# A change to a kernel

A Trainium2 kernel in Tile for eight cores. Each change is traced through the code before it is run; then its result is given, and at the end why.

## The inputs

From the reference program:

~~~python
kernel_name = 'mk_recurrent_d1_jaxref_r2_8f5a67'
_drawn_inputs = setup_float32
def setup_float32(seed: int=0):
    np.random.seed(seed)
    _w = jnp.asarray
    def _L0_attn_setup():
        import jax, jax.numpy as jnp
        import numpy as np
        from jax import lax
        B, S, H = (8, 2048, 512)
        key = jax.random.key(0)
        ks = jax.random.split(key, 9)
        x = jax.random.normal(ks[0], (B, S, H), dtype=jnp.float32)
        time_decay = jax.random.normal(ks[1], (H,), dtype=jnp.float32) * 0.01
        time_mix_k = jnp.ones((H,), dtype=jnp.float32) * 0.5
        time_mix_v = jnp.ones((H,), dtype=jnp.float32) * 0.5
        time_mix_r = jnp.ones((H,), dtype=jnp.float32) * 0.5
        sc = 1.0 / np.sqrt(H)
        Wk = jax.random.uniform(ks[2], (H, H), jnp.float32, -sc, sc)
        Wv = jax.random.uniform(ks[3], (H, H), jnp.float32, -sc, sc)
        Wr = jax.random.uniform(ks[4], (H, H), jnp.float32, -sc, sc)
        Wo = jax.random.uniform(ks[5], (H, H), jnp.float32, -sc, sc)
        return {'x': x, 'time_decay': time_decay, 'time_mix_k': time_mix_k, 'time_mix_v': time_mix_v, 'time_mix_r': time_mix_r, 'Wk': Wk, 'Wv': Wv, 'Wr': Wr, 'Wo': Wo}
    _L0_attn_in = _L0_attn_setup()
    def _L0_ffn_setup():
        import jax, jax.numpy as jnp
        import numpy as np
        INT8_MAX = 127.0
        def _absmax_scale(x, axes):
            amax = jnp.max(jnp.abs(x), axis=axes, keepdims=True)
            return jnp.maximum(amax, 1e-12) / INT8_MAX
        key = jax.random.key(0)
        k1, k2 = jax.random.split(key)
        lhs = jax.random.normal(k1, (4, 4096, 512), dtype=jnp.float32)
        rhs = jax.random.normal(k2, (512, 512), dtype=jnp.float32)
        return {'lhs': lhs, 'rhs': rhs}
    _L0_ffn_in = _L0_ffn_setup()
    _d = {'L0_attn_x': _L0_attn_in['x'], 'L0_attn_time_decay': _L0_attn_in['time_decay'], 'L0_attn_time_mix_k': _L0_attn_in['time_mix_k'], 'L0_attn_time_mix_v': _L0_attn_in['time_mix_v'], 'L0_attn_time_mix_r': _L0_attn_in['time_mix_r'], 'L0_attn_Wk': _L0_attn_in['Wk'], 'L0_attn_Wv': _L0_attn_in['Wv'], 'L0_attn_Wr': _L0_attn_in['Wr'], 'L0_attn_Wo': _L0_attn_in['Wo'], 'L0_ffn_rhs': _L0_ffn_in['rhs']}
    _x0 = _d['L0_attn_x']
    _d['L0_attn_x'] = jax.random.normal(jax.random.fold_in(jax.random.key(0), 1), (8, 2048, 512), dtype=_x0.dtype)
    del _x0
    return _d
def setup_float32(seed=0):
    import zlib
    import numpy as np
    out = dict(_drawn_inputs(seed))
    spreads = {'L0_attn_time_mix_k': (0.5, 0.2),
     'L0_attn_time_mix_v': (0.5, 0.2),
     'L0_attn_time_mix_r': (0.5, 0.2)}
    factors = {'L0_attn_time_decay': 8.0}
    for name, (base, spread) in spreads.items():
        noise = np.random.default_rng([zlib.crc32(name.encode()), seed]).standard_normal(out[name].shape)
        drawn = base * np.exp(spread * noise) if base else spread * noise
        out[name] = jnp.asarray(drawn.astype(out[name].dtype))
    for name, factor in factors.items():
        out[name] = (out[name] * factor).astype(out[name].dtype)
    return out
def setup_inputs():
    return {k: jnp.asarray(v).astype(jnp.bfloat16) for k, v in setup_float32(0).items()}
~~~

## The kernel

This version passes the check below.

~~~python
from concourse import mybir
import concourse.bass as bass
from concourse.masks import make_identity
from concourse.libnrt import PhysicalAddress
from concourse.replica_groups import get_dma_mask_from_physical, logical_to_physical_core_id
A = mybir.AluOpType
AF = mybir.ActivationFunctionType
AX = mybir.AxisListType
BF, F16, F32 = mybir.dt.bfloat16, mybir.dt.float16, mybir.dt.float32
POOL, SP = mybir.EngineType.Pool, mybir.EngineType.SP
MAGIC = 1536.0
GROUPS = [(0, 2), (2, 2), (4, 4), (8, 4), (12, 4)]
def input_shard_spec():
    return {"L0_attn_x": (("core_a", "core_b", "hbm"), None, None)}
def kernel(tc, ins, outs):
    nc = tc.nc
    V, S, G, T = nc.vector, nc.scalar, nc.gpsimd, nc.tensor
    out = outs[0]
    x_d = ins["L0_attn_x"]
    with tc.sbuf_pool(name="const", bufs=1) as cp, tc.sbuf_pool(name="xp", bufs=1) as xp, \
            tc.sbuf_pool(name="wk", bufs=2) as wk, \
            tc.psum_pool(name="pt", bufs=2) as pt, tc.psum_pool(name="pm", bufs=3) as pm:
        wp_cm = tc.sbuf_pool(name="prep", bufs=1)
        wp = wp_cm.__enter__()
        xs = {}
        for g, (t0, n) in enumerate(GROUPS):
            xs[g] = xp.tile([128, n, 512], BF, name=f"x{g}")
        def load_x(eng, g, a, b):
            t0 = GROUPS[g][0]
            eng.dma_start(out=xs[g][:, a:b, :], in_=x_d[0, (t0 + a) * 128:(t0 + b) * 128, :].rearrange("(t p) c -> p t c", p=128))
        vec = cp.tile([12, 128], BF, name="vec")
        wn = {}
        def load_w(eng, k, nm):
            w = wp.tile([128, 4, 512], BF, name=f"w{k}")
            eng.dma_start(out=w[:], in_=ins[nm][:, :].rearrange("(b p) c -> p b c", p=128))
            wn[k] = w
        load_x(nc.sync, 0, 0, 1)
        load_w(nc.scalar, "q", "L0_ffn_rhs")
        load_x(nc.sync, 0, 1, 2)
        load_w(nc.sync, "r", "L0_attn_Wr")
        load_w(nc.scalar, "o", "L0_attn_Wo")
        load_w(nc.sync, "v", "L0_attn_Wv")
        for i, nm in enumerate(("L0_attn_time_decay", "L0_attn_time_mix_v", "L0_attn_time_mix_r")):
            nc.gpsimd.dma_start(out=vec[4 * i:4 * i + 4, :], in_=ins[nm][:].rearrange("(b p) -> b p", p=128))
        for g in range(1, len(GROUPS)):
            load_x(nc.sync, g, 0, GROUPS[g][1])
        idh = cp.tile([128, 128], F16, name="idh")
        make_identity(nc, idh[:])
        idb = cp.tile([128, 128], BF, name="idb")
        V.tensor_copy(idb[:], idh[:])
        magic = cp.tile([128, 1], F32, name="magic")
        V.memset(magic[:], MAGIC)
        mhalf = cp.tile([128, 4], F32, name="mhalf")
        V.memset(mhalf[:], -0.5)
        pv = pt.tile([128, 12], BF, name="pv", tag="tp")
        T.transpose(pv[:], vec[:], idb[:12, :12])
        dec = cp.tile([128, 4], F32, name="dec")
        e1 = cp.tile([128, 4], F32, name="e1")
        S.activation(e1[:], pv[:, 0:4], AF.Exp)
        S.activation(dec[:], e1[:], AF.Exp, scale=-1.0)
        tm = cp.tile([128, 8], F32, name="tm")
        V.tensor_copy(tm[:], pv[:, 4:12])
        tn = cp.tile([128, 8], F32, name="tn")
        V.tensor_scalar(tn[:], tm[:], -1.0, 1.0, op0=A.mult, op1=A.add)
        qT, vin, rin, sts, lss, hold = {}, {}, {}, {}, {}, {}
        def stage_a1(g):
            n = GROUPS[g][1]
            x = xs[g]
            mv = wk.tile([128, 4, 2], F32, name="mv")
            for t in range(n):
                bs = wk.tile([128, 6], F32, name="bs", bufs=4)
                V.bn_stats(bs[:], x[:, t, :])
                V.bn_aggr(mv[:, t, :], bs[:])
            ve = wk.tile([128, 4], F32, name="ve")
            V.tensor_scalar(ve[:, :n], mv[:, :n, 1], 1e-5, None, op0=A.add)
            rstd = wk.tile([128, 4], F32, name="rstd")
            G.tensor_tensor(rstd[:, :n], ve[:, :n], mhalf[:, :n], op=A.pow)
            xn = wk.tile([128, 4, 512], F16, name="xn")
            nb = wk.tile([128, 4], F32, name="nb")
            V.scalar_tensor_tensor(nb[:, :n], mv[:, :n, 0], -1.0, rstd[:, :n], op0=A.mult, op1=A.mult)
            for t in range(n):
                if g == 0:
                    V.tensor_scalar(xn[:, t, :], x[:, t, :], rstd[:, t:t + 1], nb[:, t:t + 1], op0=A.mult, op1=A.add)
                else:
                    G.tensor_scalar(xn[:, t, :], x[:, t, :], rstd[:, t:t + 1], nb[:, t:t + 1], op0=A.mult, op1=A.add)
            am = wk.tile([128, 4], F32, name="am")
            V.tensor_reduce(am[:, :n], xn[:, :n, :], axis=AX.X, op=A.max, apply_absolute_value=True)
            ls = wk.tile([128, 4], F32, name="ls", bufs=4)
            V.tensor_scalar(ls[:, :n], am[:, :n], 1e-12, 1.0 / 127.0, op0=A.max, op1=A.mult)
            lss[g] = ls
            c = wk.tile([128, 4], F32, name="c")
            V.reciprocal(c[:, :n], ls[:, :n])
            q = wk.tile([128, 4, 512], F16, name="q", bufs=1)
            for t in range(n):
                if g == 0:
                    V.tensor_scalar(q[:, t, :], xn[:, t, :], c[:, t:t + 1], magic[:, 0:1], op0=A.mult, op1=A.add)
                else:
                    G.tensor_scalar(q[:, t, :], xn[:, t, :], c[:, t:t + 1], magic[:, 0:1], op0=A.mult, op1=A.add)
            hold[g] = (xn, q)
        def stage_a2(g):
            n = GROUPS[g][1]
            N = n * 128
            xn, q = hold.pop(g)
            tvx = wk.tile([128, 4, 512], F16, name="tvx")
            trx = wk.tile([128, 4, 512], F16, name="trx")
            st = wk.tile([128, 4, 514], F16, name="st")
            sts[g] = st
            if g == 0:
                V.memset(st[:, :, 1:2], 0.0)
            else:
                pn = GROUPS[g - 1][1] * 128
                V.tensor_copy(st[:, :, 1:2], sts[g - 1][:, :, 1 + pn:2 + pn])
            vi = wk.tile([128, 4, 512], F16, name="vi", bufs=1)
            ri = wk.tile([128, 4, 512], F16, name="ri", bufs=1)
            for hp in range(2):
                ps = pt.tile([128, 2, 512], F16, name="ps", tag="tp")
                for h in range(2):
                    hb = 2 * hp + h
                    for t in range(n):
                        T.transpose(ps[:, h, t * 128:(t + 1) * 128], xn[:, t, hb * 128:(hb + 1) * 128], idh[:])
                for h in range(2):
                    hb = 2 * hp + h
                    init = 0.0 if g == 0 else sts[g - 1][:, hb, 1 + pn:2 + pn]
                    V.tensor_tensor_scan(st[:, hb, 2:2 + N], dec[:, hb:hb + 1].to_broadcast([128, N]), ps[:, h, :N], init, op0=A.mult, op1=A.add)
                    S.activation(tvx[:, hb, :N], ps[:, h, :N], AF.Copy, scale=tm[:, hb:hb + 1])
                    S.activation(trx[:, hb, :N], ps[:, h, :N], AF.Copy, scale=tm[:, 4 + hb:5 + hb])
            qt = wk.tile([128, 4, 512], F16, name="qt")
            for hp in range(2):
                ps = pt.tile([128, 2, 512], F16, name="ps", tag="tp")
                for h in range(2):
                    hb = 2 * hp + h
                    for t in range(n):
                        T.transpose(ps[:, h, t * 128:(t + 1) * 128], q[:, t, hb * 128:(hb + 1) * 128], idh[:])
                S.activation(qt[:, 2 * hp:2 * hp + 2, :N], ps[:, :, :N], AF.Copy, bias=-MAGIC)
            qT[g] = qt
            for (dst, k) in ((ri, 4), (vi, 0)):
                for hb in range(4):
                    if g == 0:
                        V.tensor_scalar(dst[:, hb, :N], st[:, hb, 1:1 + N], tn[:, k + hb:k + hb + 1], 1.0, op0=A.mult, op1=A.mult)
                    else:
                        G.tensor_scalar(dst[:, hb, :N], st[:, hb, 1:1 + N], tn[:, k + hb:k + hb + 1], 1.0, op0=A.mult, op1=A.mult)
            V.tensor_tensor(trx[:, :, :N], ri[:, :, :N], trx[:, :, :N], op=A.add)
            V.tensor_tensor(tvx[:, :, :N], vi[:, :, :N], tvx[:, :, :N], op=A.add)
            vin[g], rin[g] = tvx, trx
        WrT = cp.tile([128, 4, 512], BF, name="WrT")
        WoT = wp.tile([128, 4, 512], BF, name="WoT")
        Gm = cp.tile([128, 4, 512], BF, name="Gm")
        Wq = cp.tile([128, 4, 512], BF, name="Wq")
        def transpose_w(src, dst, idn, dt=BF):
            for hp in range(2):
                ps = pm.tile([128, 2, 512], dt, name="mm")
                for h in range(2):
                    hb = 2 * hp + h
                    for ob in range(4):
                        T.transpose(ps[:, h, ob * 128:(ob + 1) * 128], src[:, ob, hb * 128:(hb + 1) * 128], idn[:])
                dst(hp, ps)
        def to(w):
            return lambda hp, ps: S.copy(w[:, 2 * hp:2 * hp + 2, :], ps[:])
        def prep():
            ra = cp.tile([128, 4], F32, name="ra")
            rc = cp.tile([128, 4], F32, name="rc")
            rsc = cp.tile([128, 4], F32, name="rsc")
            rq = wp.tile([128, 4, 512], F16, name="rq")
            rd = wp.tile([128, 4, 512], BF, name="rd")
            def quant(hp, ps):
                sl = slice(2 * hp, 2 * hp + 2)
                V.tensor_reduce(ra[:, sl], ps[:], axis=AX.X, op=A.max, apply_absolute_value=True)
                V.tensor_scalar(rsc[:, sl], ra[:, sl], 1e-12, 1.0 / 127.0, op0=A.max, op1=A.mult)
                V.reciprocal(rc[:, sl], rsc[:, sl])
                for h in range(2):
                    ob = 2 * hp + h
                    S.activation(rq[:, ob, :], ps[:, h, :], AF.Identity, bias=magic[:], scale=rc[:, ob:ob + 1])
                    V.tensor_scalar(rd[:, ob, :], rq[:, ob, :], -MAGIC, rsc[:, ob:ob + 1], op0=A.add, op1=A.mult)
            transpose_w(wn["q"], quant, idb)
            transpose_w(wn["r"], to(WrT), idb)
            transpose_w(rd, to(Wq), idb)
        def prep2():
            transpose_w(wn["o"], to(WoT), idb)
            for hp in range(2):
                ps = pm.tile([128, 2, 512], F32, name="mm")
                for h in range(2):
                    hb = 2 * hp + h
                    for jb in range(4):
                        T.matmul(ps[:, h, :], lhsT=wn["v"][:, jb, hb * 128:(hb + 1) * 128], rhs=WoT[:, jb, :], start=(jb == 0), stop=(jb == 3))
                S.activation(Gm[:, 2 * hp:2 * hp + 2, :], ps[:], AF.Copy, scale=0.5)
        outs_sb = {}
        def mm(src, w, tl):
            ps = pm.tile([128, 2, 512], F32, name="mm")
            for i in range(2):
                t = tl + i
                for hb in range(4):
                    T.matmul(ps[:, i, :], lhsT=src[:, hb, t * 128:(t + 1) * 128], rhs=w[:, hb, :], start=(hb == 0), stop=(hb == 3))
            return ps
        def stage_b(g, pr):
            t0 = 2 * pr
            pa = mm(qT[g], Wq, t0)
            gg = wk.tile([128, 2, 512], BF, name="gg")
            for i in range(2):
                S.activation(gg[:, i, :], pa[:, i, :], AF.Silu, scale=lss[g][:, t0 + i:t0 + i + 1])
            pr_ = mm(rin[g], WrT, t0)
            th = wk.tile([128, 2, 512], BF, name="th")
            S.activation(th[:], pr_[:], AF.Tanh, scale=0.5)
            pv_ = mm(vin[g], Gm, t0)
            t1 = wk.tile([128, 2, 512], BF, name="t1")
            V.scalar_tensor_tensor(t1[:], th[:], 1.0, pv_[:], op0=A.add, op1=A.mult)
            V.tensor_tensor(t1[:], t1[:], gg[:], op=A.mult)
            o = xs[g][:, t0:t0 + 2, :]
            G.tensor_tensor(o, t1[:], o, op=A.add)
            return o
        stage_a1(0)
        prep()
        stage_a2(0)
        prep2()
        wp_cm.__exit__(None, None, None)
        with tc.sbuf_pool(name="land", bufs=1, reuse_waits="tile") as lp:
            land = [lp.tile([128, 7, 2, 512], BF, name=f"l{k}") for k in range(8)]
            with tc.collective(replica_groups=[list(range(8))], shared_outs=[t[:] for t in land], sems=8) as cc:
                def send(k, o):
                    for arm in tc.SwitchCoreId([POOL, SP], n=128):
                        rank = arm.logical % 8
                        base = arm.logical - rank
                        phys = [logical_to_physical_core_id(base + r, arm.node_id_4) for r in range(8)]
                        dst = PhysicalAddress.from_phys(phys[0] % 128, node_id=arm.node_id_4)
                        masks = {r: get_dma_mask_from_physical(phys[r], phys[0]) for r in range(1, 8)}
                        rows = slice(k * 256, (k + 1) * 256)
                        if rank:
                            cc.remote_dma(land[k][:, rank - 1, :, :], o, remote_sem=cc.sems[k], pid=dst.pnc, routing_id=dst.rid, dma_engine_mask=masks[rank])
                        else:
                            if k == 0:
                                cc.wait_entry_barrier(synchronizes=[])
                            nc.sync.dma_start(out=out[0, rows, :].rearrange("(t p) c -> p t c", p=128), in_=o)
                            cc.wait_inc(cc.sems[k], sum(m.bit_count() for m in masks.values()), acquire=[land[k][:]])
                            for r in range(7):
                                nc.sync.dma_start(out=out[r + 1, rows, :].rearrange("(t p) c -> p t c", p=128), in_=land[k][:, r, :, :])
                k = 0
                stage_a1(1)
                for g in range(len(GROUPS)):
                    if g + 1 < len(GROUPS):
                        stage_a2(g + 1)
                    if g + 2 < len(GROUPS):
                        stage_a1(g + 2)
                    for pr in range(GROUPS[g][1] // 2):
                        o = stage_b(g, pr)
                        send(k, o)
                        k += 1
~~~

## The check

Each version is built for the chip and then run in the instruction-level simulator with its race detector on. The run must end, and the outputs must be finite and agree with the reference within bounds. A version can fail by a data race, a semaphore race, a deadlock, NaN or inf, wrong values, a read of memory that it has not written, or a refusal by the build. The simulator fills memory that was never written with NaN and refuses most reads of bytes that still belong to an earlier tile. Tile gives a tile its slot at its first write; tiles of one tag take their slots in the order in which the code first writes them, while other ready work may be reordered; a deadlock over slots is found when the kernel is built. The race detector takes semaphore waits and drains, with what follows from them, as order. Queue order serves between TensorE's matmuls and transposes, except in the row-tile case below; on another engine it does not order a compute instruction's write after an earlier compute instruction's read, whatever the distance. It also counts as data races, when nothing orders them, two engines on one PSUM bank and 32-partition quadrant, reads included; two matmuls from different row tiles of one tiling mode into one bank and quadrant; and two Pool instructions in which different Q7 cores both read or both write the same 16 partitions, the cores being counted from each operand's start partition. A wait on an engine's compute instruction covers its earlier compute instructions. Most reads of SBUF or PSUM bytes last written under another tensor's name are refused, padding included.

## Change 1, to the kernel above

~~~diff
--- before.py
+++ after.py
@@ -9,6 +9,7 @@
 BF, F16, F32 = mybir.dt.bfloat16, mybir.dt.float16, mybir.dt.float32
 POOL, SP = mybir.EngineType.Pool, mybir.EngineType.SP
 MAGIC = 1536.0
+EPS = 2.0 ** -20
 GROUPS = [(0, 2), (2, 2), (4, 4), (8, 4), (12, 4)]
 def input_shard_spec():
     return {"L0_attn_x": (("core_a", "core_b", "hbm"), None, None)}
@@ -60,8 +61,19 @@
         S.activation(dec[:], e1[:], AF.Exp, scale=-1.0)
         tm = cp.tile([128, 8], F32, name="tm")
         V.tensor_copy(tm[:], pv[:, 4:12])
-        tn = cp.tile([128, 8], F32, name="tn")
-        V.tensor_scalar(tn[:], tm[:], -1.0, 1.0, op0=A.mult, op1=A.add)
+        sm = cp.tile([128, 8], F32, name="sm")
+        G.tensor_scalar(sm[:], tm[:], 0.0, EPS, op0=A.abs_max, op1=A.is_lt)
+        ta = cp.tile([128, 8], F32, name="ta")
+        V.scalar_tensor_tensor(ta[:], sm[:], 2.0 * EPS, tm[:], op0=A.mult, op1=A.add)
+        ti = cp.tile([128, 8], F32, name="ti")
+        V.reciprocal(ti[:], ta[:])
+        rho = cp.tile([128, 8], F32, name="rho")
+        V.tensor_scalar(rho[:], tm[:], -1.0, 1.0, op0=A.mult, op1=A.add)
+        V.tensor_tensor(rho[:], rho[:], ti[:], op=A.mult)
+        V.tensor_tensor(rho[:, 0:4], rho[:, 0:4], dec[:], op=A.subtract)
+        V.tensor_tensor(rho[:, 4:8], rho[:, 4:8], dec[:], op=A.subtract)
+        th2 = cp.tile([128, 4], F32, name="th2")
+        V.tensor_scalar(th2[:], ta[:, 0:4], 0.5, None, op0=A.mult)
         qT, vin, rin, sts, lss, hold = {}, {}, {}, {}, {}, {}
         def stage_a1(g):
             n = GROUPS[g][1]
@@ -101,8 +113,6 @@
             n = GROUPS[g][1]
             N = n * 128
             xn, q = hold.pop(g)
-            tvx = wk.tile([128, 4, 512], F16, name="tvx")
-            trx = wk.tile([128, 4, 512], F16, name="trx")
             st = wk.tile([128, 4, 514], F16, name="st")
             sts[g] = st
             if g == 0:
@@ -110,8 +120,8 @@
             else:
                 pn = GROUPS[g - 1][1] * 128
                 V.tensor_copy(st[:, :, 1:2], sts[g - 1][:, :, 1 + pn:2 + pn])
-            vi = wk.tile([128, 4, 512], F16, name="vi", bufs=1)
-            ri = wk.tile([128, 4, 512], F16, name="ri", bufs=1)
+            vi = wk.tile([128, 4, 512], BF, name="vi")
+            ri = wk.tile([128, 4, 512], BF, name="ri")
             for hp in range(2):
                 ps = pt.tile([128, 2, 512], F16, name="ps", tag="tp")
                 for h in range(2):
@@ -122,8 +132,6 @@
                     hb = 2 * hp + h
                     init = 0.0 if g == 0 else sts[g - 1][:, hb, 1 + pn:2 + pn]
                     V.tensor_tensor_scan(st[:, hb, 2:2 + N], dec[:, hb:hb + 1].to_broadcast([128, N]), ps[:, h, :N], init, op0=A.mult, op1=A.add)
-                    S.activation(tvx[:, hb, :N], ps[:, h, :N], AF.Copy, scale=tm[:, hb:hb + 1])
-                    S.activation(trx[:, hb, :N], ps[:, h, :N], AF.Copy, scale=tm[:, 4 + hb:5 + hb])
             qt = wk.tile([128, 4, 512], F16, name="qt")
             for hp in range(2):
                 ps = pt.tile([128, 2, 512], F16, name="ps", tag="tp")
@@ -135,13 +143,10 @@
             qT[g] = qt
             for (dst, k) in ((ri, 4), (vi, 0)):
                 for hb in range(4):
-                    if g == 0:
-                        V.tensor_scalar(dst[:, hb, :N], st[:, hb, 1:1 + N], tn[:, k + hb:k + hb + 1], 1.0, op0=A.mult, op1=A.mult)
-                    else:
-                        G.tensor_scalar(dst[:, hb, :N], st[:, hb, 1:1 + N], tn[:, k + hb:k + hb + 1], 1.0, op0=A.mult, op1=A.mult)
-            V.tensor_tensor(trx[:, :, :N], ri[:, :, :N], trx[:, :, :N], op=A.add)
-            V.tensor_tensor(tvx[:, :, :N], vi[:, :, :N], tvx[:, :, :N], op=A.add)
-            vin[g], rin[g] = tvx, trx
+                    eng = V if g == 0 or k == 0 else G
+                    eng.tensor_scalar(dst[:, hb, :N], st[:, hb, 1:1 + N], rho[:, k + hb:k + hb + 1], 1.0, op0=A.mult, op1=A.mult)
+                V.tensor_tensor(dst[:, :, :N], dst[:, :, :N], st[:, :, 2:2 + N], op=A.add)
+            vin[g], rin[g] = vi, ri
         WrT = cp.tile([128, 4, 512], BF, name="WrT")
         WoT = wp.tile([128, 4, 512], BF, name="WoT")
         Gm = cp.tile([128, 4, 512], BF, name="Gm")
@@ -172,7 +177,11 @@
                     S.activation(rq[:, ob, :], ps[:, h, :], AF.Identity, bias=magic[:], scale=rc[:, ob:ob + 1])
                     V.tensor_scalar(rd[:, ob, :], rq[:, ob, :], -MAGIC, rsc[:, ob:ob + 1], op0=A.add, op1=A.mult)
             transpose_w(wn["q"], quant, idb)
-            transpose_w(wn["r"], to(WrT), idb)
+            def wr_evac(hp, ps):
+                for h in range(2):
+                    hb = 2 * hp + h
+                    S.activation(WrT[:, hb, :], ps[:, h, :], AF.Copy, scale=ta[:, 4 + hb:5 + hb])
+            transpose_w(wn["r"], wr_evac, idb)
             transpose_w(rd, to(Wq), idb)
         def prep2():
             transpose_w(wn["o"], to(WoT), idb)
@@ -182,7 +191,7 @@
                     hb = 2 * hp + h
                     for jb in range(4):
                         T.matmul(ps[:, h, :], lhsT=wn["v"][:, jb, hb * 128:(hb + 1) * 128], rhs=WoT[:, jb, :], start=(jb == 0), stop=(jb == 3))
-                S.activation(Gm[:, 2 * hp:2 * hp + 2, :], ps[:], AF.Copy, scale=0.5)
+                    S.activation(Gm[:, hb, :], ps[:, h, :], AF.Copy, scale=th2[:, hb:hb + 1])
         outs_sb = {}
         def mm(src, w, tl):
             ps = pm.tile([128, 2, 512], F32, name="mm")
~~~

### Trace

1. Hunks, in the diff's order.
   - The constant `EPS = 2**-20` is added.
   - `tn` is replaced by `sm`, `ta`, `ti`, `rho` ([128,8] F32) and `th2` ([128,4] F32) in `cp`. One new Pool instruction writes `sm`; the rest run on Vector.
   - `tvx` and `trx` (F16, two slots each) are dropped.
   - `vi` and `ri` go from F16 with `bufs=1` to BF with the pool's two slots.
   - The two ScalarE reads of `ps` (tag `tp`) go.
   - The mix loop now writes `dst = rho*st_prev`, then adds `st[:, :, 2:2+N]`. `vin`/`rin` become `vi`/`ri`.
   - `WrT` is evacuated per `h` with scale `ta[:, 4+hb]`.
   - `Gm` is evacuated per `h`, inside the `h` loop, with scale `th2[:, hb]`.

2. Is the algebra the same? The scan `op0=A.mult, op1=A.add` gives st[2+s] = dec·st[1+s] + x[s]. The old mix was tm·x + (1−tm)·prev. Substituting x = new − dec·prev gives tm·(new + ((1−tm)/tm − dec)·prev). The new lines compute `rho` = (1−tm)·(1/ta) − dec, and the mix is new + rho·prev. The factor tm has to reappear in the weights, per input channel.

3. Does the factor land on the right axis? `vec` rows 0–3 are decay, 4–7 mix_v, 8–11 mix_r. After `tm = pv[:, 4:12]`, columns 0–3 are v and 4–7 are r. `dec` has one column per channel block, so subtracting it from both halves is right.

   `transpose_w` takes `src[:, ob, hb*128:...]` to `ps[:, h, ob*128:...]`, so the partitions of `WrT[:, hb, :]` are the weight's column channels hb·128+p. `mm` contracts `src[:, hb, ...]` with `w[:, hb, :]` over those same partitions, so `ta[:, 4+hb]` is the per-channel r factor.

   In `Gm` the output partitions come from `lhsT=wn["v"][:, jb, hb*128:...]`, the same channel order. `th2 = 0.5*ta[:, 0:4]` supplies both the v factor and the old 0.5. For hp=1, h=0, hb is 2 in both places. The axes agree.

4. Can the reciprocal give inf or NaN? tm is 0.5·exp(0.2·noise), roughly 0.25 to 1. `sm` is then 0 and `ta` = tm. A tm of exactly 0 would make `sm` = 1 and `ta` = 2·EPS, still finite. `rho` ranges from about −0.4 to a few units. Nothing overflows.

5. Is bf16 coarse enough to break values? Product and sum are each rounded to about 2^-9 relative. Where tm is near 1, `rho` is near −dec and cancels dec·prev, but the cancelled term is about a third of the state, so the absolute error stays at rounding size. The F16 state's error enters through new − dec·prev and is smaller. The weights were already BF; scaling before rounding adds no more than one such rounding. The products sit behind the tanh and SiLU gates and a residual add. The bound itself is not printed, but nothing grows.

6. Who writes each new name before its first read? `tm` is written by Vector, then `sm` by Pool, then `ta`, `ti`, `rho` and `th2` by Vector. `dec` comes from ScalarE several lines earlier. All are traced before `prep()`, which reads `ta`, and before `prep2()`, which reads `th2`. These are tracked tiles, so the Vector→Pool→Vector hops and the in-place `rho` updates get semaphore waits. The Trainium skill warns that Vector's drain alone does not protect a same-engine read after write; the tile dependencies supply the wait here.

7. Is the Pool instruction legal? `G.tensor_scalar(sm[:], tm[:], 0.0, EPS, op0=A.abs_max, op1=A.is_lt)` has SBUF operands, F32, partition start 0, so the rule that GpSimd cannot access PSUM is met. Pool already runs `tensor_scalar` with mult/add and a `pow`. Whether the build accepts `abs_max` and `is_lt` on Pool is not shown, and the Trainium skill does not say. This stays the largest uncertainty, without a printed line against it. `abs_max` with 0.0 gives |tm|, and `is_lt` gives 1 or 0, as `ta` needs.

8. Slots of `vi`/`ri`. g=0 writes slot 0. In the loop's first trip `stage_a2(1)` writes slot 1, then `stage_b(0, 0)` reads slot 0. The second trip's `stage_a2(2)` takes slot 0 after those matmuls, which are earlier in the code. At g=3, `stage_a2(4)` reuses slot 0 after both `stage_b(2, ·)`, and `stage_b(3, ·)` reads slot 1. At g=4 there is no further writer. With `bufs=1`, `stage_a2(1)` would have waited for a reader not yet written; the diff drops that argument.

9. `st` slots. The new late reader is `V.tensor_tensor(dst..., st[:, :, 2:2 + N])`, inside the same `stage_a2(g)`. `st(g+2)` takes that slot only after it and after `stage_a2(g+1)`'s carry reads, all earlier in the code. The add reads columns 2..1+N: 256 columns for g=0 and 1, 512 for g=2 to 4, all written by the four scans. `st[:, :, 1:2]` is set by the memset or the carry copy, so no unwritten column is read.

10. Does a removed wait matter? The ScalarE reads of `ps` are gone with their releases. The remaining reader is the scan, and the transposes of the `tp` tile that reuses its slot wait on that tile's release. One engine fewer shares the bank.

11. PSUM in `prep2`. `ps` is [128,2,512] F32: 4 KiB, two banks, one per `h`. The ScalarE read of `ps[:, 0, :]` may overlap matmuls into `ps[:, 1, :]`, which is the other bank. Each read depends on its own four matmuls, the last with `stop` at jb=3. In `wr_evac` the BF tile is a single bank, but `dst(hp, ps)` is called after all eight transposes, and both readers are ScalarE. The skill's collision rule is by bank and quadrant, and neither case breaks it.

12. Pool neighbours. The `ri` scalings and the `q`/`xn` work all start at partition 0, so core k stays on its own 16 partitions. Vector's in-place add on `ri` follows Pool's writes through tile dependencies, with both SBUF inputs starting in quadrant 0.

13. Space: `wk` loses 16 KiB for `tvx`/`trx` and gains 8 KiB for second slots; the [128,8] tiles are tiny. The `land` and `wp` tiles, the sends and their semaphores are unchanged, and `vi`/`ri` live outside `wp`.

14. Weighing: no race, slot cycle or unwritten read was found, and the algebra closes. The riskiest new access is the longer-lived `vi`/`ri`, closed by `vi = wk.tile([128, 4, 512], BF, name="vi")` with the pool's two slots. Residual doubt is a refusal of the Pool `abs_max`/`is_lt` line, then bf16 tolerance. A pass is forecast.

Verdict before the run: it passes the check (chance of passing: 71 in 100).

### Result

The version was refused by the build.

~~~text
AssertionError: tensor_scalar on nc.gpsimd: op0=abs_max and op1=is_lt must each be one of bypass, add, subtract, mult, max, min, is_equal, is_gt, is_ge, is_le, is_lt, the Pool engine's TENSOR_SCALAR op set (neuron-cc: NCC_IXCG966 "Instruction engine check failed (Pool)"; a bit-vector op pair is a Vector-engine-only form there, NCC_IBIR766). not_equal and the bit-vector ops run on nc.vector.tensor_scalar; divide, pow, mod and abs_max on neither engine's tensor_scalar
~~~

## Trying a fix

The message refuses `G.tensor_scalar(sm[:], tm[:], 0.0, EPS, op0=A.abs_max, op1=A.is_lt)`. Of the two operations, `is_lt` is in the printed Pool set and `abs_max` is not. Step 7 left both open. Change 1 added this line, and it is the only printed use of `abs_max`. Moving it to Vector would not help, since the message gives `abs_max` to neither engine's `tensor_scalar`. One repair is to supply |tm| from other operations and keep the guard: with the `ta` line kept, `sm` is to be 1 where |tm| < EPS and 0 elsewhere. The larger of -tm and tm is exactly |tm|, which one Vector `scalar_tensor_tensor` with `mult` and `max` gives. Pool can then compare with `is_lt` and multiply by 1.0, both in its set.

~~~diff
--- before.py
+++ after.py
@@ -63,5 +63,6 @@
         V.tensor_copy(tm[:], pv[:, 4:12])
         sm = cp.tile([128, 8], F32, name="sm")
-        G.tensor_scalar(sm[:], tm[:], 0.0, EPS, op0=A.abs_max, op1=A.is_lt)
+        V.scalar_tensor_tensor(sm[:], tm[:], -1.0, tm[:], op0=A.mult, op1=A.max)
+        G.tensor_scalar(sm[:], sm[:], EPS, 1.0, op0=A.is_lt, op1=A.mult)
         ta = cp.tile([128, 8], F32, name="ta")
         V.scalar_tensor_tensor(ta[:], sm[:], 2.0 * EPS, tm[:], op0=A.mult, op1=A.add)
~~~

Both Pool operations are now in the printed set, and |tm| is exact, so the guard keeps its meaning. The extra Vector write and the in-place Pool update of `sm` are tracked by Tile, start at partition 0 and need no new space. The remaining risks are that `max` as the second operation of `scalar_tensor_tensor` is refused, or that the refusal hid a fault in the bf16 mix or its tolerance. Both look small, so a pass is likely. Chance of passing: 86 in 100.

The patched version passed the check.

The run confirms that the build accepts `mult` with `max` on Vector and `is_lt` with `mult` on Pool, and that the outputs agree. The patched version was not run on a chip. The patch cures the fault and keeps the guard, at the price of one more Vector instruction. With these inputs tm stays far above `EPS`, so `sm` is 0 and the values did not exercise the guard.

## Why change 1 failed

Operation sets belong to an engine and an instruction form together. By the message, a Pool `tensor_scalar` takes only the listed operations, and one outside the list stops the build before any order or value is examined. Before the change, Pool's `tensor_scalar` lines used only `mult` and `add`, and absolute values came from `apply_absolute_value=True` in Vector's `tensor_reduce`.

The trace in hindsight. Step 7 went wrong. It quoted the right line and named the right doubt, then let it stand as residual risk because no printed line spoke against it. It also leaned on "Pool already runs `tensor_scalar` with mult/add and a `pow`". The `pow` is in `G.tensor_tensor(rstd[:, :n], ve[:, :n], mhalf[:, :n], op=A.pow)`, a different instruction, and the message allows no `pow` in `tensor_scalar`, so that neighbour was no evidence. A first use of an operation in an engine's form deserved more than a residual doubt.

Steps 2, 3, 8 and 11, on the algebra, the axes, the slots and the banks, are consistent with the patched version, which keeps those lines.

To carry over. When a change adds an ALU operation that an instruction form has not used before in the kernel, check it against that engine's operation set for that very form; `pow` in a Pool `tensor_tensor` says nothing about `tensor_scalar`.
